# A change to a kernel

A Trainium2 kernel in Tile. Each change is traced through the code before it is run; then its result is given, and at the end why.

## The inputs

From the reference program:

~~~python
kernel_name = 'mk_prb_d2_jaxref_r4_18b752'
~~~

The reference program's inputs, by name, type and shape:

~~~text
L0_attn_x: float32 [8, 512, 256]
L0_attn_W_DKV: float32 [256, 64]
L0_attn_W_UK: float32 [64, 256]
L0_attn_W_UV: float32 [64, 256]
L0_attn_W_UQ: float32 [256, 256]
L0_attn_W_O: float32 [256, 256]
L0_ffn_w1_w: float32 [1024, 256]
L0_ffn_w1_s: float32 [1024]
L0_ffn_w2_w: float32 [1024, 256]
L0_ffn_w2_s: float32 [1024]
L0_ffn_h1_w: float32 [1024, 1024]
L0_ffn_h1_s: float32 [1024]
L0_ffn_h2_w: float32 [1024, 1024]
L0_ffn_h2_s: float32 [1024]
L0_ffn_w3_w: float32 [256, 1024]
L0_ffn_w3_s: float32 [256]
L1_attn_Wqkv: float32 [768, 256]
L1_attn_Wout: float32 [256, 256]
L1_attn_Wpos: float32 [16, 4]
L1_attn_coeffs: float32 [4, 101]
L1_ffn_controller: float32 [256, 16, 4]
L1_ffn_f1: float32 [256, 16, 4, 64]
L1_ffn_f2: float32 [16, 4, 64, 256]
L1_ffn_bias: float32 [16, 4, 64]
~~~

## The kernel

This version passes the check below. Parts that the changes do not touch are left out, as marked.

~~~python
from collections import deque
from contextlib import ExitStack
import numpy as np
import concourse.bass as bass
import concourse.tile as tile
from concourse import mybir
from concourse._compat import with_exitstack
from concourse.masks import make_identity
F32 = mybir.dt.float32
F32R = mybir.dt.float32r
I32 = mybir.dt.int32
BF16 = mybir.dt.bfloat16
AF = mybir.ActivationFunctionType
ALU = mybir.AluOpType
AX = mybir.AxisListType
PSUM = bass.MemoryType.PSUM
DRAM = bass.MemoryType.DRAM
P = 128
B, S, D = 8, 512, 256
NT = B * S // P
TPB = S // P
H, HD = 16, 16
LAT = 64
HID = 1024
NO = HID // P
NTAP, NFILT, RES = 101, 4, 128
ES, ESZ, NE = 64, 64, 16
SKEW = 896
BIG = 1e30
EPS = 1e-5
C_GM = 0
C_TIE = 8
C_REV = 24
C_CAUSAL = 152
C_ALL = 664
# ... lines 36 to 45 left out
    at = idx[None, :] - np.arange(NTAP)[:, None]
# ... lines 47 to 50 left out
def block_kernel(ctx: ExitStack, tc: tile.TileContext, a: dict, out: bass.AP):
    nc = tc.nc
    cpool = ctx.enter_context(tc.tile_pool(name="const", bufs=1))
    dram = ctx.enter_context(tc.tile_pool(name="dram", bufs=1, space=DRAM))
    turn = [0]
    def evacuate(dst, src):
        turn[0] ^= 1
        if turn[0]:
            nc.vector.tensor_copy(dst, src)
        else:
            nc.scalar.copy(dst, src)
    x = {}
    def fetch_x(pool, b, src, tag="x", to=x):
        to[b] = pool.tile([P, TPB, D], F32, tag=tag, name="x")
        nc.sync.dma_start(to[b], src[b * S : (b + 1) * S, :].rearrange("(t p) d -> p t d", p=P))
    def leave_x(b, dst):
        nc.sync.dma_start(dst[b * S : (b + 1) * S, :].rearrange("(t p) d -> p t d", p=P), x[b])
    x1d = dram.tile([B * S, D], F32, name="x1d")
    x2d = dram.tile([B * S, D], F32, name="x2d")
    xnd = dram.tile([B * P, 2 * S], F32, name="xnd")
    cst = cpool.tile([P, C_ALL], F32, name="cst")
    nc.scalar.dma_start(cst, a["cst"])
    ident = cpool.tile([P, P], F32, name="ident")
    make_identity(nc, ident)
    def load_k(pool, name, width, eng, k=D):
        t = pool.tile([P, k // P, width], F32, name=name)
        eng.dma_start(t, a[name].rearrange("(k p) n -> p k n", p=P))
        return t
    mv = cpool.tile([P, 2, NT, 2], F32, name="mv")
    rstd = cpool.tile([P, 2, NT], F32, name="rstd")
    power = cpool.tile([P, TPB], F32, name="power")
    nc.gpsimd.memset(power, -0.5)
    def norm_stats(layer, b, pool):
        for _ in norm_steps(layer, b, pool):
            pass
    def norm_steps(layer, b, pool):
        for t in range(TPB):
            st = pool.tile([P, 6], F32, tag="bn", name="bn")
            nc.vector.bn_stats(st, x[b][:, t, :])
            nc.vector.bn_aggr(mv[:, layer, b * TPB + t, :], st)
            if t % 2:
                yield
        ve = pool.tile([P, TPB], F32, tag="ve", name="ve")
        nc.vector.tensor_scalar_add(ve, mv[:, layer, b * TPB : (b + 1) * TPB, 1], EPS)
        yield
        r0 = pool.tile([P, TPB], F32, tag="r0", name="r0")
        nc.gpsimd.tensor_tensor(r0, ve, power, ALU.pow)
        yield
        r2 = pool.tile([P, TPB], F32, tag="r2", name="r2")
        nc.vector.tensor_mul(r2, r0, r0)
        nc.vector.tensor_mul(r2, r2, ve)
        nc.vector.tensor_scalar(r2, r2, -0.5, 1.5, ALU.mult, ALU.add)
        nc.vector.tensor_mul(rstd[:, layer, b * TPB : (b + 1) * TPB], r0, r2)
    def normalise(layer, b, t, dst, src=None):
        i = b * TPB + t
        nc.vector.tensor_scalar(
            dst, (x[b] if src is None else src)[:, t, :], mv[:, layer, i, 0:1], rstd[:, layer, i : i + 1], ALU.subtract, ALU.mult
        )
    def transpose_tiles(srcs, dst, psum, tag):
        for _ in transpose_steps(srcs, dst, psum, tag, evacuate):
            pass
    def transpose_steps(srcs, dst, psum, tag, evacuate):
        for i in range(0, len(srcs), 2):
            ps = psum.tile([P, 2, 2, P], F32, tag=tag, name="xT_ps")
            for j in range(2):
                for d in range(2):
                    nc.tensor.transpose(ps[:, d, j, :], srcs[i + j][:, d * P : (d + 1) * P], ident)
            yield
            evacuate(
                dst[:, :, i * P : (i + 2) * P],
                ps.rearrange("p d j q -> p d (j q)"),
            )
            yield
    ROW_M = 96
    def split(pool, ps, scale, dst):
        rows = dst.rearrange("(h l i) t -> l h i t", l=2, i=HD)
        hi = pool.tile([P, S], F32R, tag="hi", name="hi")
        nc.scalar.activation(hi, ps, AF.Copy, scale=scale)
        nc.sync.dma_start(rows[0], hi.bitcast(F32))
        yield
        lo = pool.tile([P, S], F32R, tag="lo", name="lo")
        nc.vector.scalar_tensor_tensor(lo, ps, scale, hi.bitcast(F32), ALU.mult, ALU.subtract)
        nc.sync.dma_start(rows[1], lo.bitcast(F32))
    ORDERED = {
        mybir.EngineType.PE,
# ... lines 136 to 140 left out
    def pause():
        for _ in range(2):
            yield
    class Attention:
        def __init__(self, st, causal, order, lag, stacks, bias_of, w_out, fetch, done, cn_bufs):
            self.eager = not causal
            self.late = 3 if causal else 1
            self.causal, self.order, self.lag, self.bias_of = causal, order, lag, bias_of
            self.w_out, self.fetch, self.done = w_out, fetch, done
            pool = lambda name, bufs, **k: st.enter_context(tc.tile_pool(name=name, bufs=bufs, **k))
            self.ps_s = pool("ps_s", 3 if causal else 2, space=PSUM)
            self.ps_t = pool("ps_t", 2 if causal else 3, space=PSUM)
            self.ps_c = pool("ps_c", 1, space=PSUM)
            self.ps_m = pool("ps_m", 2, space=PSUM)
            self.fixed = pool("stacks", 1)
            self.work = pool("aw", 2)
            self.pts = pool("pts", 3)
            self.prp = pool("prep", 2)
            self.cnp = pool("cn", cn_bufs)
            self.stacks = []
            for i in range(stacks):
                qs = self.fixed.tile([P, 4, S], F32R, name=f"qs{i}")
                ks = self.fixed.tile([P, 4, S], F32R, name=f"ks{i}")
                self.stacks.append((qs, ks))
            self.vst = []
            for i in range(2 if causal else 1):
                self.vst.append(self.fixed.tile([P, 4, TPB, 4, 2 * HD], F32, name=f"vst{i}"))
            self.qd = {b: dram.tile([2 * D, S], F32, name=f"qd{int(causal)}{b}") for b in range(B)}
            self.kd = {b: dram.tile([2 * D, S], F32, name=f"kd{int(causal)}{b}") for b in range(B)}
            self.vd = {b: dram.tile([P, 4 * S], F32, name=f"vd{int(causal)}{b}") for b in range(B)}
            self.jobs = {}
            self.cn = {}
            self.tasks = deque()
            self.spare = deque()
        def clear(self, i):
            qs, ks = self.stacks[i]
            nc.gpsimd.memset(qs[64:, :, :].bitcast(F32), 0.0)
            nc.gpsimd.memset(ks[64:, :, :].bitcast(F32), 0.0)
            nc.gpsimd.memset(ks[ROW_M : ROW_M + 2, :, :].bitcast(F32), -1.0)
            if i < len(self.vst):
                nc.gpsimd.memset(self.vst[i], 1.0)
        def keep_v(self, b, t, v_ps, copy=nc.vector.tensor_copy):
            copy(
                self.vst[b % len(self.vst)][:, :, t : t + 2, :, :HD].rearrange("p g j r e -> p j g r e"),
                v_ps.rearrange("p j (g r e) -> p j g r e", g=4, e=HD),
            )
        def leave_v(self, b):
            nc.sync.dma_start(self.vd[b], self.vst[b % len(self.vst)].rearrange("p g j r e -> p (g j r e)"))
        def load(self, t):
            if t >= len(self.order):
                return
            b, g = self.order[t]
            if 0 < t < len(self.stacks):
                self.clear(t)
            qs, ks = self.stacks[t % len(self.stacks)]
            rows = slice(g * 8 * HD, (g + 1) * 8 * HD)
            q = self.qd[b][rows, :].rearrange("(r p) t -> p r t", p=2 * HD)
            k = self.kd[b][rows, :].rearrange("(r p) t -> p r t", p=2 * HD)
            for i in range(2):
                nc.sync.dma_start(qs[32 * i : 32 * i + 32].bitcast(F32), q)
            nc.sync.dma_start(ks[0:32].bitcast(F32), k)
            nc.sync.dma_start(ks[32:48].bitcast(F32), k[16:32])
            nc.sync.dma_start(ks[48:64].bitcast(F32), k[0:16])
            v = self.work.tile([P, TPB, 4, 2 * HD], F32, tag="v", name="v", bufs=len(self.stacks) + 1)
            nc.sync.dma_start(v.rearrange("p j r e -> p (j r e)"), self.vd[b][:, g * S : (g + 1) * S])
            least = self.work.tile([P, TPB, 4], F32, tag="least", name="least", bufs=3)
            self.jobs[t] = {"qs": qs, "ks": ks, "v": v, "least": least, "p": {}}
        def first(self, s, r):
            t, c = divmod(s, 4)
            job = self.jobs[t]
            width = (c + 1) * P if self.causal else S
            n = max(width, 256)
            ps = self.ps_s.tile([P, S], F32, tag="s", name="s_ps")
            nc.tensor.matmul(
                ps[:, :n],
                lhsT=job["qs"][:ROW_M, r, c * P : (c + 1) * P],
                rhs=job["ks"][:ROW_M, r, :n],
                start=True,
                stop=True,
            )
            if self.causal:
                add = cst[:, C_CAUSAL + 384 - c * P : C_CAUSAL + S]
            else:
                add = self.bias_of(self.order[t][1], r, c)
            junk = self.work.tile([P, S], F32, tag="junk", name="junk")
            nc.vector.tensor_tensor_reduce(
                junk[:, :width], ps[:, :width], add, 1.0, 3e38, ALU.add, ALU.min, job["least"][:, c, r : r + 1]
            )
        def maxima(self, t):
            job = self.jobs[t]
            parts = self.work.tile([P, TPB, 2, 4], F32R, tag="parts", name="parts")
            nc.vector.tensor_copy(parts[:, :, 0, :], job["least"])
            nc.vector.tensor_tensor(parts[:, :, 1, :], job["least"], parts[:, :, 0, :].bitcast(F32), ALU.subtract)
            yield
            yield from pause()
            ps = self.ps_m.tile([8, S], F32, tag="m", name="m_ps")
# ... lines 237 to 241 left out
            rows = self.work.tile([8, S], F32R, tag="rows", name="rows", bufs=1)
            nc.scalar.copy(rows, ps)
            for part in range(2):
                nc.sync.dma_start(
                    job["qs"][ROW_M + part : ROW_M + part + 1].bitcast(F32), rows[4 * part : 4 * part + 4, :].bitcast(F32)
                )
            yield
        def second(self, n, r):
            t, j = divmod(n, 4)
            job = self.jobs[t]
            lo = j * P if self.causal else 0
            base = min(lo, 256)
            if r == 0:
                job["p"][j] = self.pts.tile([P, 4, S], F32, tag="pt", name="pt")
            pt = job["p"][j]
            pair = base == 256
            if not pair or r % 2 == 0:
                job["t"] = self.ps_t.tile([P, S], F32, tag="t", name="t_ps")
            ps = job["t"]
            at = 256 * (1 - r % 2) if pair else 0
            nc.tensor.matmul(
                ps[:, base - at : S - at],
                lhsT=job["ks"][:, r, j * P : (j + 1) * P],
                rhs=job["qs"][:, r, base:],
                start=True,
                stop=True,
            )
            if not self.causal:
                nc.vector.tensor_tensor(pt[:, r, :], ps, self.bias_of(self.order[t][1], r, j), ALU.add)
                nc.scalar.activation(pt[:, r, :], pt[:, r, :], AF.Exp, scale=-1.0)
            elif not pair:
                nc.scalar.activation(pt[:, r, lo:], ps[:, lo:], AF.Exp, scale=-1.0)
            elif r % 2:
                nc.scalar.activation(
                    pt[:, r - 1 : r + 1, lo:],
                    ps.rearrange("p (r q) -> p r q", r=2)[:, :, lo - 256 :],
                    AF.Exp,
                    scale=-1.0,
                )
            if self.causal and r == 3:
                nc.gpsimd.affine_select(
                    out=pt[:, :, lo : lo + P],
                    in_=pt[:, :, lo : lo + P],
                    pattern=[[0, 4], [1, P]],
                    compare_op=ALU.is_ge,
                    fill=0.0,
                    base=0,
                    channel_multiplier=-1,
                )
        def weigh(self, n):
            t, j = divmod(n, 4)
            job = self.jobs[t]
            lo = j * P if self.causal else 0
            if j == 0:
                job["ctx"] = self.ps_c.tile([P, S], F32, tag="c", name="ctx_ps")
            for r in range(4):
                nc.tensor.matmul(
                    job["ctx"][32 * r : 32 * r + 32, lo:],
                    lhsT=job["v"][:, j, r, :],
                    rhs=job["p"][j][:, r, lo:],
                    start=(j == 0),
                    stop=(j == 3),
                )
        def take(self, t):
            cx = self.work.tile([P, S], F32, tag="cx", name="cx")
            nc.scalar.copy(cx, self.jobs.pop(t)["ctx"])
            return self.finish(t, cx)
        def finish(self, t, cx):
            b, g = self.order[t]
            if g == 3 and self.fetch is not None:
                self.fetch(b)
            yield from pause()
            tp = self.ps_m.tile([P, TPB, P], F32, tag="m", name="tp_ps")
            for c in range(TPB):
                nc.tensor.transpose(tp[:, c, :], cx[:, c * P : (c + 1) * P], ident)
            yield True
            by_head = tp.rearrange("p c (r e) -> p c r e", e=2 * HD)
            inv = self.work.tile([P, TPB, 4], F32, tag="inv", name="inv")
            nc.vector.reciprocal(inv, by_head[:, :, :, HD])
            if b not in self.cn:
                self.cn[b] = self.cnp.tile([P, TPB, D], F32, tag="cn", name="cn")
            nc.vector.tensor_tensor(
                self.cn[b][:, :, g * 4 * HD : (g + 1) * 4 * HD].rearrange("p c (r e) -> p c r e", e=HD),
                by_head[:, :, :, :HD],
                inv.unsqueeze(3).to_broadcast([P, TPB, 4, HD]),
                ALU.mult,
            )
            yield
            if g < 3:
                return
            yield from pause()
            cn = self.cn.pop(b)
            cnT = self.work.tile([P, 2, S], F32, tag="cnT", name="cnT", bufs=1)
            for d in range(2):
                ps = self.ps_m.tile([P, S], F32, tag="m", name="ct_ps")
                for c in range(TPB):
                    nc.tensor.transpose(ps[:, c * P : (c + 1) * P], cn[:, c, d * P : (d + 1) * P], ident)
                yield True
                nc.scalar.copy(cnT[:, d, :], ps)
                yield
            yield from pause()
            for c in range(0, TPB, 2):
                ps = self.ps_m.tile([P, 2, D], F32, tag="m", name="o_ps")
                for i in range(2):
                    for d in range(2):
                        nc.tensor.matmul(
                            ps[:, i, :],
                            lhsT=cnT[:, d, (c + i) * P : (c + i + 1) * P],
                            rhs=self.w_out[:, d, :],
                            start=(d == 0),
                            stop=(d == 1),
                        )
                yield True
                nc.vector.tensor_add(x[b][:, c : c + 2, :], x[b][:, c : c + 2, :], ps)
                yield
            self.done(b)
        def run(self, extra):
            jobs = len(self.order)
            behind, urgent, held = deque(), deque(), [None]
            def advance(queue, n=1):
                for _ in range(n):
                    while queue:
                        try:
                            next(queue[0])
                            break
                        except StopIteration:
                            queue.popleft()
            def close():
                while held[0] or urgent or behind:
                    queue = held[0] or urgent or behind
                    try:
                        held[0] = queue if next(queue[0]) else None
                        return
                    except StopIteration:
                        queue.popleft()
                        held[0] = None
            extra(-1)
            advance(self.tasks, 6)
            self.clear(0)
            while self.tasks:
                advance(self.tasks)
            self.load(0)
            for n in range(-self.lag, 4 * jobs + 1):
                s = n + self.lag
                if s < 4 * jobs and s % 4 == 0:
                    extra(s // 4)
                if s < 4 * jobs and s % 4 == (0 if self.causal else 2):
                    if s // 4 % 4 == 3:
                        while self.tasks:
                            advance(self.tasks)
                    self.load(s // 4 + 1)
                for r in range(4):
                    if s < 4 * jobs:
                        self.first(s, r)
                    if 0 <= n < 4 * jobs:
                        self.second(n, r)
                    if r == self.late and 0 <= n - 1 < 4 * jobs:
                        self.weigh(n - 1)
                        if n % 4 == 0:
                            behind.append(self.take(n // 4 - 1))
                    close()
                    if self.eager:
                        advance(self.spare)
                        advance(self.tasks)
                    else:
                        advance(self.tasks or self.spare)
                if s < 4 * jobs and s % 4 == 3:
                    urgent.append(self.maxima(s // 4))
            while behind or urgent:
                close()
            while self.spare:
                advance(self.spare)
    def project(pool, psum, tag, lhs_of, rhs_of, nk, n_chunks, keep):
        for m in range(n_chunks):
            ps = psum.tile([P, S], F32, tag=tag, name="proj_ps")
            for k in range(nk):
                nc.tensor.matmul(ps, lhsT=lhs_of(k, m), rhs=rhs_of(k), start=(k == 0), stop=(k == nk - 1))
            yield
            yield from keep(m, ps)
            yield
    vbias = dram.tile([H, 2 * S], F32, name="vbias")
    with ExitStack() as layer0:
        wpool = layer0.enter_context(tc.tile_pool(name="ffw", bufs=1))
        scales = {}
        for name in ("s1", "s2", "sh1", "sh2"):
            scales[name] = wpool.tile([P, NO], F32, name=name)
            nc.gpsimd.dma_start(scales[name], a[name])
        s3 = wpool.tile([P, D], F32, name="s3")
        nc.gpsimd.dma_start(s3, a["s3"].partition_broadcast(P))
        ffw = (("w1T", D, HID), ("w2T", D, HID), ("h1T", HID, HID), ("h2T", HID, HID), ("w3T", HID, D))
        copied = {n: dram.tile([k, w], F32, name=f"{n}_c") for n, k, w in ffw}
        somed = dram.tile([P, 1], I32, name="somed")
        flag = wpool.tile([1, 1], I32, name="flag")
        def look_at_weights(pool):
            bits = pool.tile([P, HID], I32, name="bits")
            nc.vector.memset(bits, 0)
            behind = None
            for n, k, w in ffw:
                rows = HID // w
                for r in range(0, k // P, rows):
                    st = pool.tile([P, rows, w], F32, tag="st", name="st", bufs=2)
                    at = slice(r * P, (r + rows) * P)
                    if behind is not None:
                        nc.vector.tensor_tensor(bits, bits, behind, ALU.bitwise_or)
                    nc.sync.dma_start(st, a[n][at, :].rearrange("(k p) n -> p k n", p=P))
# ... lines 447 to 450 left out
            some = pool.tile([P, 1], I32, name="some")
# ... lines 452 to 454 left out
            row = pool.tile([1, P], I32, name="row")
            nc.sync.dma_start(row, somed.rearrange("p o -> o p"))
            yield
            nc.vector.tensor_reduce(flag, row, AX.X, ALU.max)
            yield
        with ExitStack() as st:
            qkvw = st.enter_context(tc.tile_pool(name="qkvw", bufs=1))
            wdkv = load_k(qkvw, "wdkv", LAT, nc.scalar)
            wuq = load_k(qkvw, "wuq", D, nc.scalar)
            wuk = qkvw.tile([LAT, D], F32, name="wuk")
            nc.scalar.dma_start(wuk, a["wuk"])
            wuv = qkvw.tile([LAT, D], F32, name="wuv")
            nc.scalar.dma_start(wuv, a["wuv"])
            wo = load_k(qkvw, "wo", D, nc.scalar)
            xpool = st.enter_context(tc.tile_pool(name="x0", bufs=4))
            sp = st.enter_context(tc.tile_pool(name="setup", bufs=1))
            looks = look_at_weights(sp)
            coef = sp.tile([NFILT, NTAP], F32, name="coef")
            nc.gpsimd.dma_start(coef, a["coeffs"])
            wpos = sp.tile([NFILT, H], F32, name="wpos")
            nc.gpsimd.dma_start(wpos, a["wposT"])
            def bias_by_distance():
                t_ps = att.ps_m.tile([NTAP, H], F32, tag="m", name="t_ps")
                nc.tensor.matmul(t_ps, lhsT=coef, rhs=wpos, start=True, stop=True)
                yield
                taps = sp.tile([NTAP, H], F32, name="taps")
                nc.vector.tensor_scalar_mul(taps, t_ps, -1.0)
                yield
                for i in range(2):
                    half = slice(i * S, (i + 1) * S)
                    ramp = sp.tile([NTAP, S], F32, tag="ramp", name="ramp")
                    nc.gpsimd.dma_start(ramp, a["ramp"][:, half])
                    vb_ps = att.ps_m.tile([H, S], F32, tag="m", name="vb_ps")
                    nc.tensor.matmul(vb_ps, lhsT=taps, rhs=ramp, start=True, stop=True)
                    yield
                    vb = sp.tile([H, S], F32, tag="vb", name="vb")
                    evacuate(vb, vb_ps)
                    nc.gpsimd.dma_start(vbias[:, half], vb)
                    yield
            def prep0(b):
                pool, psum = att.prp, att.ps_m
                yield from norm_steps(0, b, pool)
                xn = [pool.tile([P, D], F32, tag="xn", name="xn", bufs=4) for _ in range(TPB)]
                for t in range(TPB):
                    normalise(0, b, t, xn[t])
                    if t % 2:
                        yield
                yield from pause()
                xnT = pool.tile([P, 2, S], F32, tag="xnT", name="xnT")
                for i in range(0, TPB, 2):
                    yield from transpose_steps(xn[i : i + 2], xnT[:, :, i * P : (i + 2) * P], psum, "m", evacuate)
                nc.sync.dma_start(xnd[b * P : (b + 1) * P, :], xnT.rearrange("p k n -> p (k n)"))
                yield from pause()
                c_ps = psum.tile([LAT, S], F32, tag="m", name="c_ps")
                for k in range(2):
                    nc.tensor.matmul(c_ps, lhsT=wdkv[:, k, :], rhs=xnT[:, k, :], start=(k == 0), stop=(k == 1))
                ckv = pool.tile([LAT, S], F32, tag="ckv", name="ckv")
                yield
                evacuate(ckv, c_ps)
                yield
                yield from project(
                    pool, psum, "m", lambda k, m: wuq[:, k, m * P : (m + 1) * P], lambda k: xnT[:, k, :], 2, 2,
                    lambda m, ps: split(pool, ps, -(HD**-0.5), att.qd[b][2 * m * P : 2 * (m + 1) * P, :]),
                )
                yield from project(
                    pool, psum, "m", lambda k, m: wuk[:, m * P : (m + 1) * P], lambda k: ckv, 1, 2,
                    lambda m, ps: split(pool, ps, 1.0, att.kd[b][2 * m * P : 2 * (m + 1) * P, :]),
                )
                for t in range(0, TPB, 2):
                    v_ps = psum.tile([P, 2, D], F32, tag="m", name="v_ps")
                    for j in range(2):
                        nc.tensor.matmul(
                            v_ps[:, j, :], lhsT=ckv[:, (t + j) * P : (t + j + 1) * P], rhs=wuv, start=True, stop=True
                        )
                    yield
                    att.keep_v(b, t, v_ps)
                    yield
                att.leave_v(b)
            def extra0(t):
                if t < 0:
                    fetch_x(xpool, 0, a["x"])
                    fetch_x(xpool, 1, a["x"])
                    att.tasks.append(prep0(0))
                    return
                if t % 4 == 0 and t // 4 + 1 < B:
                    att.tasks.append(prep0(t // 4 + 1))
                if t % 4 == 3 and t // 4 + 2 < B:
                    fetch_x(xpool, t // 4 + 2, a["x"])
                if t == 3:
                    att.spare.append(bias_by_distance())
                if t % 4:
                    next(looks, None)
            att = Attention(
                st, True, [(b, g) for b in range(B) for g in range(4)], 7, 4, None, wo, None, lambda b: leave_x(b, x1d), 2
            )
            with tc.manual_schedule(engines=ORDERED):
                att.run(extra0)
                assert next(looks, None) is None
        def feed_forward(fast):
            WT = F32R if fast else F32
            with ExitStack() as st:
                wp = st.enter_context(tc.tile_pool(name="ffm", bufs=1))
                xin = st.enter_context(tc.tile_pool(name="ffx", bufs=2))
                hid = st.enter_context(tc.tile_pool(name="hid", bufs=2))
                tmp = st.enter_context(tc.tile_pool(name="fft", bufs=2))
                ps_f = st.enter_context(tc.tile_pool(name="ps_f", bufs=6, space=PSUM))
                ps_o = st.enter_context(tc.tile_pool(name="ps_o", bufs=2, space=PSUM))
                xT = {}
                def fetch(b):
                    xT[b] = xin.tile([P, 2, S], F32, tag="xT", name="xT")
                    nc.sync.dma_start(xT[b].rearrange("p k n -> p (k n)"), xnd[b * P : (b + 1) * P, :])
                    fetch_x(xin, b, x1d)
                fetch(0)
                ws = {}
                for n, k, w in ffw:
                    ws[n] = wp.tile([P, k // P, w], WT, name=f"{n}_m")
                    src = (copied[n] if fast else a[n]).rearrange("(k p) n -> p k n", p=P)
                    dst = ws[n].bitcast(F32) if fast else ws[n]
                    for q in range(0, k // P, 2):
                        nc.sync.dma_start(dst[:, q : q + 2, :], src[:, q : q + 2, :])
                def parts(t, k, value):
                    if not fast:
                        return
                    nc.vector.tensor_copy(t[0][:, k, :], value)
                    nc.vector.tensor_tensor(t[1][:, k, :], value, t[0][:, k, :].bitcast(F32), ALU.subtract)
                def hidden(n):
                    if fast:
                        return [hid.tile([P, n, S], F32R, tag=f"h{n}{i}", name=f"h{n}{i}") for i in range(2)]
                    return [hid.tile([P, n, S], F32, tag=f"h{n}", name=f"h{n}")]
                def product(ps, pairs):
                    for i, (l, r) in enumerate(pairs):
                        nc.tensor.matmul(ps, lhsT=l, rhs=r, start=(i == 0), stop=(i == len(pairs) - 1))
                for b in range(B):
# ... lines 588 to 596 left out
                    def place(t, o):
                        return tmp.tile([P, S], F32, tag="hf", name="hf") if fast else t[0][:, o, :]
                    for o in range(NO):
                        cols = slice(o * P, (o + 1) * P)
                        gate = ps_f.tile([P, S], F32, tag="f", name="gate")
                        product(gate, [(ws["w1T"][:, k, cols], p[:, k, :]) for k in range(2) for p in xs])
                        val = ps_f.tile([P, S], F32, tag="f", name="val")
                        product(val, [(ws["w2T"][:, k, cols], p[:, k, :]) for k in range(2) for p in xs])
                        sg = tmp.tile([P, S], F32, tag="sg", name="sg")
# ... lines 606 to 609 left out
                    for w, sc in (("h1T", "sh1"), ("h2T", "sh2")):
                        hb = hidden(NO)
                        for o in range(NO):
                            cols = slice(o * P, (o + 1) * P)
                            ps = ps_f.tile([P, S], F32, tag="f", name="hid_ps")
# ... lines 615 to 619 left out
                    for t in range(TPB):
                        rows = slice(t * P, (t + 1) * P)
                        ps = ps_o.tile([P, D], F32, tag="o", name="ffo")
                        product(ps, [(p[:, k, rows], ws["w3T"][:, k, :]) for k in range(NO) for p in ha])
                        y = tmp.tile([P, D], F32, tag="y", name="y")
# ... lines 625 to 633 left out
    x3d = dram.tile([B * S, D], F32, name="x3d")
    xn1d = dram.tile([B * S, D], F32, name="xn1d")
    with ExitStack() as st:
        lpool = st.enter_context(tc.tile_pool(name="l1", bufs=1))
        xpool = st.enter_context(tc.tile_pool(name="x1", bufs=1))
        bpool = st.enter_context(tc.tile_pool(name="bias", bufs=1))
        wqkv = load_k(lpool, "wqkvT", 3 * D, nc.scalar)
        wout = load_k(lpool, "woutT", D, nc.scalar)
        bias = {}
        def build_bias(heads):
            w = SKEW // 2
            halves = [(h, i) for h in heads for i in range(2)]
            skewed = deque()
            def read(h, i):
                sk = bpool.tile([P, w], F32, tag="sk", name="sk", bufs=3)
                row = vbias[h : h + 1, i * w : i * w + 1]
                nc.sync.dma_start(sk, bass.AP(row.tensor, row.offset, [[1, P], [1, w]]))
                skewed.append(sk)
            for at in halves[:2]:
                read(*at)
            yield
            for n, (h, i) in enumerate(halves):
                if n + 2 < len(halves):
                    read(*halves[n + 2])
                if i == 0:
                    bias[h] = bpool.tile([P, SKEW], F32, name=f"bias{h}")
                ps = att1.ps_m.tile([P, w], F32, tag="m", name="b_ps")
                nc.tensor.matmul(ps, lhsT=cst[:, C_REV : C_REV + P], rhs=skewed.popleft(), start=True, stop=True)
                nc.scalar.copy(bias[h][:, i * w : (i + 1) * w], ps)
                yield
        def prep1(b):
            pool, psum = att1.prp, att1.ps_m
            xn = pool.tile([P, TPB, D], F32, tag="xn", name="xn", bufs=1)
            for t in range(TPB):
                normalise(1, b, t, xn[:, t, :], x_in.pop(b) if t == TPB - 1 else x_in[b])
                if t % 2:
                    yield
            nc.sync.dma_start(xn1d[b * S : (b + 1) * S, :].rearrange("(t p) d -> p t d", p=P), xn)
            yield
            yield from pause()
            xt = pool.tile([P, 2, S], F32, tag="xt", name="xt", bufs=1)
            for i in range(0, TPB, 2):
                yield from transpose_steps(
                    [xn[:, i + j, :] for j in range(2)], xt[:, :, i * P : (i + 2) * P], psum, "m", nc.scalar.copy
                )
            yield from pause()
            for kind, dst, scale in ((0, att1.qd, -(HD**-0.5)), (1, att1.kd, 1.0)):
                yield from project(
                    pool,
                    psum,
                    "m",
                    lambda k, m: wqkv[:, k, kind * D + m * P : kind * D + (m + 1) * P],
                    lambda k: xt[:, k, :],
                    2,
                    2,
                    lambda m, ps: split(pool, ps, scale, dst[b][2 * m * P : 2 * (m + 1) * P, :]),
                )
            for t in range(0, TPB, 2):
                v_ps = psum.tile([P, 2, D], F32, tag="m", name="v_ps")
                for j in range(2):
                    for k in range(2):
                        nc.tensor.matmul(
                            v_ps[:, j, :],
                            lhsT=xt[:, k, (t + j) * P : (t + j + 1) * P],
                            rhs=wqkv[:, k, 2 * D : 3 * D],
                            start=(k == 0),
                            stop=(k == 1),
                        )
                yield
                att1.keep_v(b, t, v_ps, nc.scalar.copy)
                yield
            att1.leave_v(b)
        x_in = {}
        def extra1(t):
            if t < 0:
                fetch_x(xpool, 0, x2d, "in", x_in)
                att1.tasks.append(build_bias(range(4)))
                att1.tasks.append(prep1(0))
                return
            if t == 0:
                fetch_x(xpool, 1, x2d, "in", x_in)
            if t < 3:
                att1.spare.append(build_bias(range(4 * t + 4, 4 * t + 8)))
            if t % 4 == 0 and t // 4 + 1 < B:
                att1.tasks.append(prep1(t // 4 + 1))
            if t % 4 == 3 and t // 4 + 2 < B:
                fetch_x(xpool, t // 4 + 2, x2d, "in", x_in)
        att1 = Attention(
            st,
            False,
            [(b, g) for b in range(B) for g in range(4)],
            6,
            3,
            lambda g, r, c: bias[4 * g + r][:, (TPB - 1 - c) * P : (TPB - 1 - c) * P + S],
            wout,
            lambda b: fetch_x(xpool, b, x2d),
# ... lines 730 to 732 left out
        with tc.manual_schedule(engines=ORDERED):
            att1.run(extra1)
    NG = 64
    TT = 8
    NQ = 4
    QS = ES // NQ
    with ExitStack() as st:
        fpool = st.enter_context(tc.tile_pool(name="experts", bufs=1))
        xpool = st.enter_context(tc.tile_pool(name="x", bufs=B))
        work = st.enter_context(tc.tile_pool(name="mw", bufs=2))
        one = st.enter_context(tc.tile_pool(name="mw1", bufs=1))
        ps_a = st.enter_context(tc.tile_pool(name="ps_a", bufs=2, space=PSUM))
        ps_b = st.enter_context(tc.tile_pool(name="ps_b", bufs=6, space=PSUM))
        ctrl = load_k(fpool, "ctrl", ES, nc.scalar)
        fbias = fpool.tile([P, ES // 2], F32, name="fbias")
        nc.scalar.dma_start(fbias, a["fbias"])
        f1, f2 = [], []
        for qd in range(NQ):
            t1 = fpool.tile([P, 2, QS * ESZ], F32, tag=f"f1_{qd}", name=f"f1_{qd}")
            nc.sync.dma_start(
                t1, a["f1"][:, qd * QS * ESZ : (qd + 1) * QS * ESZ].rearrange("(k p) n -> p k n", p=P)
            )
            f1.append(t1)
            t2 = fpool.tile([P, QS // 2, D], F32, tag=f"f2_{qd}", name=f"f2_{qd}")
            nc.sync.dma_start(
                t2, a["f2"][qd * QS * ESZ : (qd + 1) * QS * ESZ, :].rearrange("(r p) n -> p r n", p=P)
            )
            f2.append(t2)
        def tok(ch, tt):
            return ch * 2 + tt // TPB, tt % TPB
        def route(ch):
            perm_ps = ps_a.tile([P, TT, ES], F32, tag="a", name="perm_ps")
            for i in range(2):
                xt = one.tile([P, 2, S], F32, tag="xt", name="xt")
                transpose_tiles([xn1[2 * ch + i][:, t, :] for t in range(TPB)], xt, ps_a, "a")
                l_ps = ps_b.tile([ES, S], F32, tag="b", name="l_ps")
# ... lines 769 to 772 left out
                lg = work.tile([ES, S // NE, NE], F32, tag="lg", name="lg")
# ... lines 774 to 779 left out
                top = work.tile([ES, S // NE], F32, tag="top", name="top")
                nc.vector.tensor_reduce(top, lg, AX.X, ALU.max)
                won = work.tile([ES, S // NE, NE], F32, tag="won", name="won")
# ... lines 783 to 790 left out
            perm = work.tile([P, TT, ES], F32, tag="perm", name="perm")
            evacuate(perm, perm_ps)
            return perm
        def gather(ch, qd, perm):
            sel = work.tile([P, 2, QS, NG], F32, tag="sel", name="sel")
            permT = work.tile([P, TT, P], F32, tag="permT", name="permT")
            for t0 in range(0, TT, 4):
                pt_ps = ps_a.tile([P, 4, P], F32, tag="a", name="pmT_ps")
                for t1 in range(t0, t0 + 4, 2):
                    g_ps = ps_b.tile([P, 2, 2, P], F32, tag="b", name="g_ps")
                    for j in range(2):
                        tt = t1 + j
                        b, t = tok(ch, tt)
                        bd = work.tile([P, 8, QS], F32, tag="bd", name="bd", bufs=4)
# ... lines 805 to 826 left out
        def up(qd, sel):
            u_ps = ps_b.tile([P, QS // 2, NG], F32, tag="b", name="u_ps")
# ... lines 829 to 838 left out
            inner = work.tile([P, QS // 2, NG], F32, tag="inner", name="inner")
# ... lines 840 to 847 left out
        def combine(ch, qd, inner, permT):
            down = work.tile([P, 2, NG, QS], F32, tag="down", name="down")
            for d in range(2):
                d_ps = [ps_b.tile([P, QS // 2, NG], F32, tag="b", name="d_ps") for _ in range(2)]
# ... lines 852 to 865 left out
            for t1 in range(0, TT, 2):
                i_ps = ps_b.tile([P, 2, D], F32, tag="b", name="i_ps")
# ... lines 868 to 874 left out
                rows = work.tile([P, 2, D], F32, tag="rows", name="rows")
                evacuate(rows, i_ps)
                y_ps = ps_b.tile([P, 2, D], F32, tag="b", name="y_ps")
# ... lines 878 to 888 left out
        for b in range(B):
            xn1[b] = fpool.tile([P, TPB, D], F32, tag=f"xn{b}", name=f"xn1_{b}")
# ... lines 891 to 903 left out
def kernel(**inputs):
# ... lines 905 to 907 left out
    def columns(v):
        return v.reshape(-1, P).T
# ... lines 910 to 940 left out
    for name, v in laid.items():
        v = np.ascontiguousarray(v)
        arrays[f"in_{name}"] = v
        args[name] = nc.dram_tensor(f"in_{name}", v.shape, mybir.dt.from_np(v.dtype), kind="ExternalInput").ap()
    out = nc.dram_tensor("out_0", (B * S, D), F32, kind="ExternalOutput").ap()
# ... lines 946 to 950 left out
~~~

## The check

Each version is built for the chip and then run in the instruction-level simulator with its race detector on. The run must end, and the outputs must be finite and agree with the reference within bounds. A version can fail by a data race, a semaphore race, a deadlock, NaN or inf, wrong values, a read of memory that it has not written, or a refusal by the build. The simulator fills memory that was never written with NaN and refuses most reads of bytes that still belong to an earlier tile. Tile gives a tile its slot at its first write; tiles of one tag take their slots in the order in which the code first writes them, while other ready work may be reordered; a deadlock over slots is found when the kernel is built. The race detector takes semaphore waits and drains, with what follows from them, as order. Queue order serves between TensorE's matmuls and transposes, except in the row-tile case below; on another engine it does not order a compute instruction's write after an earlier compute instruction's read, whatever the distance. It also counts as data races, when nothing orders them, two engines on one PSUM bank and 32-partition quadrant, reads included; two matmuls from different row tiles of one tiling mode into one bank and quadrant; and two Pool instructions in which different Q7 cores both read or both write the same 16 partitions, the cores being counted from each operand's start partition. A wait on an engine's compute instruction covers its earlier compute instructions. Most reads of SBUF or PSUM bytes last written under another tensor's name are refused, padding included.

## Change 1, to the kernel above

~~~diff
--- before.py
+++ after.py
@@ -144,7 +144,7 @@
     class Attention:
         def __init__(self, st, causal, order, lag, stacks, bias_of, w_out, fetch, done, cn_bufs):
             self.eager = not causal
-            self.late = 3 if causal else 1
+            self.late = (1, 3) if causal else (2, 0)
             self.causal, self.order, self.lag, self.bias_of = causal, order, lag, bias_of
             self.w_out, self.fetch, self.done = w_out, fetch, done
             pool = lambda name, bufs, **k: st.enter_context(tc.tile_pool(name=name, bufs=bufs, **k))
@@ -163,13 +163,13 @@
                 ks = self.fixed.tile([P, 4, S], F32R, name=f"ks{i}")
                 self.stacks.append((qs, ks))
             self.vst = []
-            for i in range(2 if causal else 1):
+            for i in range(2):
                 self.vst.append(self.fixed.tile([P, 4, TPB, 4, 2 * HD], F32, name=f"vst{i}"))
             self.qd = {b: dram.tile([2 * D, S], F32, name=f"qd{int(causal)}{b}") for b in range(B)}
             self.kd = {b: dram.tile([2 * D, S], F32, name=f"kd{int(causal)}{b}") for b in range(B)}
-            self.vd = {b: dram.tile([P, 4 * S], F32, name=f"vd{int(causal)}{b}") for b in range(B)}
             self.jobs = {}
             self.cn = {}
+            self.taken = set()
             self.tasks = deque()
             self.spare = deque()
         def clear(self, i):
@@ -180,12 +180,11 @@
             if i < len(self.vst):
                 nc.gpsimd.memset(self.vst[i], 1.0)
         def keep_v(self, b, t, v_ps, copy=nc.vector.tensor_copy):
+            assert b < len(self.vst) or (b - len(self.vst), 3) in self.taken
             copy(
                 self.vst[b % len(self.vst)][:, :, t : t + 2, :, :HD].rearrange("p g j r e -> p j g r e"),
                 v_ps.rearrange("p j (g r e) -> p j g r e", g=4, e=HD),
             )
-        def leave_v(self, b):
-            nc.sync.dma_start(self.vd[b], self.vst[b % len(self.vst)].rearrange("p g j r e -> p (g j r e)"))
         def load(self, t):
             if t >= len(self.order):
                 return
@@ -201,10 +200,8 @@
             nc.sync.dma_start(ks[0:32].bitcast(F32), k)
             nc.sync.dma_start(ks[32:48].bitcast(F32), k[16:32])
             nc.sync.dma_start(ks[48:64].bitcast(F32), k[0:16])
-            v = self.work.tile([P, TPB, 4, 2 * HD], F32, tag="v", name="v", bufs=len(self.stacks) + 1)
-            nc.sync.dma_start(v.rearrange("p j r e -> p (j r e)"), self.vd[b][:, g * S : (g + 1) * S])
             least = self.work.tile([P, TPB, 4], F32, tag="least", name="least", bufs=3)
-            self.jobs[t] = {"qs": qs, "ks": ks, "v": v, "least": least, "p": {}}
+            self.jobs[t] = {"qs": qs, "ks": ks, "v": self.vst[b % len(self.vst)][:, g], "least": least, "p": {}}
         def first(self, s, r):
             t, c = divmod(s, 4)
             job = self.jobs[t]
@@ -267,8 +264,12 @@
                 stop=True,
             )
             if not self.causal:
-                nc.vector.tensor_tensor(pt[:, r, :], ps, self.bias_of(self.order[t][1], r, j), ALU.add)
-                nc.scalar.activation(pt[:, r, :], pt[:, r, :], AF.Exp, scale=-1.0)
+                bias = self.bias_of(self.order[t][1], r, j)
+                if r == 0 or (r == 1 and n % 2):
+                    nc.vector.tensor_tensor(pt[:, r, :], ps, bias, ALU.add)
+                else:
+                    nc.scalar.copy(pt[:, r, :], ps)
+                    nc.gpsimd.tensor_tensor(pt[:, r, :], pt[:, r, :], bias, ALU.add)
             elif not pair:
                 nc.scalar.activation(pt[:, r, lo:], ps[:, lo:], AF.Exp, scale=-1.0)
             elif r % 2:
@@ -288,6 +289,9 @@
                     base=0,
                     channel_multiplier=-1,
                 )
+        def exp(self, n, half):
+            pt = self.jobs[n // 4]["p"][n % 4][:, 2 * half : 2 * half + 2, :]
+            nc.scalar.activation(pt, pt, AF.Exp, scale=-1.0)
         def weigh(self, n):
             t, j = divmod(n, 4)
             job = self.jobs[t]
@@ -303,6 +307,7 @@
                     stop=(j == 3),
                 )
         def take(self, t):
+            self.taken.add(self.order[t])
             cx = self.work.tile([P, S], F32, tag="cx", name="cx")
             nc.scalar.copy(cx, self.jobs.pop(t)["ctx"])
             return self.finish(t, cx)
@@ -381,7 +386,8 @@
             while self.tasks:
                 advance(self.tasks)
             self.load(0)
-            for n in range(-self.lag, 4 * jobs + 1):
+            after, slot = self.late
+            for n in range(-self.lag, 4 * jobs + after):
                 s = n + self.lag
                 if s < 4 * jobs and s % 4 == 0:
                     extra(s // 4)
@@ -395,13 +401,16 @@
                         self.first(s, r)
                     if 0 <= n < 4 * jobs:
                         self.second(n, r)
-                    if r == self.late and 0 <= n - 1 < 4 * jobs:
-                        self.weigh(n - 1)
-                        if n % 4 == 0:
-                            behind.append(self.take(n // 4 - 1))
+                    if not self.causal and r % 2 == 0 and 0 <= n - 1 < 4 * jobs:
+                        self.exp(n - 1, r // 2)
+                    if r == slot and 0 <= n - after < 4 * jobs:
+                        self.weigh(n - after)
+                        if (n - after) % 4 == 3:
+                            behind.append(self.take((n - after) // 4))
                     close()
                     if self.eager:
-                        advance(self.spare)
+                        if held[0] is None:
+                            advance(self.spare)
                         advance(self.tasks)
                     else:
                         advance(self.tasks or self.spare)
@@ -491,6 +500,7 @@
                     evacuate(vb, vb_ps)
                     nc.gpsimd.dma_start(vbias[:, half], vb)
                     yield
+            ckvs = {}
             def prep0(b):
                 pool, psum = att.prp, att.ps_m
                 yield from norm_steps(0, b, pool)
@@ -508,7 +518,7 @@
                 c_ps = psum.tile([LAT, S], F32, tag="m", name="c_ps")
                 for k in range(2):
                     nc.tensor.matmul(c_ps, lhsT=wdkv[:, k, :], rhs=xnT[:, k, :], start=(k == 0), stop=(k == 1))
-                ckv = pool.tile([LAT, S], F32, tag="ckv", name="ckv")
+                ckv = ckvs[b] = pool.tile([LAT, S], F32, tag="ckv", name="ckv")
                 yield
                 evacuate(ckv, c_ps)
                 yield
@@ -520,6 +530,8 @@
                     pool, psum, "m", lambda k, m: wuk[:, m * P : (m + 1) * P], lambda k: ckv, 1, 2,
                     lambda m, ps: split(pool, ps, 1.0, att.kd[b][2 * m * P : 2 * (m + 1) * P, :]),
                 )
+            def values0(b):
+                psum, ckv = att.ps_m, ckvs.pop(b)
                 for t in range(0, TPB, 2):
                     v_ps = psum.tile([P, 2, D], F32, tag="m", name="v_ps")
                     for j in range(2):
@@ -529,15 +541,17 @@
                     yield
                     att.keep_v(b, t, v_ps)
                     yield
-                att.leave_v(b)
             def extra0(t):
                 if t < 0:
                     fetch_x(xpool, 0, a["x"])
                     fetch_x(xpool, 1, a["x"])
                     att.tasks.append(prep0(0))
+                    att.tasks.append(values0(0))
                     return
                 if t % 4 == 0 and t // 4 + 1 < B:
                     att.tasks.append(prep0(t // 4 + 1))
+                if t % 4 == 2 and t // 4 + 1 < B:
+                    att.tasks.append(values0(t // 4 + 1))
                 if t % 4 == 3 and t // 4 + 2 < B:
                     fetch_x(xpool, t // 4 + 2, a["x"])
                 if t == 3:
@@ -661,6 +675,7 @@
                 nc.tensor.matmul(ps, lhsT=cst[:, C_REV : C_REV + P], rhs=skewed.popleft(), start=True, stop=True)
                 nc.scalar.copy(bias[h][:, i * w : (i + 1) * w], ps)
                 yield
+        xts = {}
         def prep1(b):
             pool, psum = att1.prp, att1.ps_m
             xn = pool.tile([P, TPB, D], F32, tag="xn", name="xn", bufs=1)
@@ -671,7 +686,7 @@
             nc.sync.dma_start(xn1d[b * S : (b + 1) * S, :].rearrange("(t p) d -> p t d", p=P), xn)
             yield
             yield from pause()
-            xt = pool.tile([P, 2, S], F32, tag="xt", name="xt", bufs=1)
+            xt = xts[b] = pool.tile([P, 2, S], F32, tag="xt", name="xt", bufs=1)
             for i in range(0, TPB, 2):
                 yield from transpose_steps(
                     [xn[:, i + j, :] for j in range(2)], xt[:, :, i * P : (i + 2) * P], psum, "m", nc.scalar.copy
@@ -688,6 +703,8 @@
                     2,
                     lambda m, ps: split(pool, ps, scale, dst[b][2 * m * P : 2 * (m + 1) * P, :]),
                 )
+        def values1(b):
+            psum, xt = att1.ps_m, xts.pop(b)
             for t in range(0, TPB, 2):
                 v_ps = psum.tile([P, 2, D], F32, tag="m", name="v_ps")
                 for j in range(2):
@@ -702,13 +719,13 @@
                 yield
                 att1.keep_v(b, t, v_ps, nc.scalar.copy)
                 yield
-            att1.leave_v(b)
         x_in = {}
         def extra1(t):
             if t < 0:
                 fetch_x(xpool, 0, x2d, "in", x_in)
                 att1.tasks.append(build_bias(range(4)))
                 att1.tasks.append(prep1(0))
+                att1.tasks.append(values1(0))
                 return
             if t == 0:
                 fetch_x(xpool, 1, x2d, "in", x_in)
@@ -716,6 +733,8 @@
                 att1.spare.append(build_bias(range(4 * t + 4, 4 * t + 8)))
             if t % 4 == 0 and t // 4 + 1 < B:
                 att1.tasks.append(prep1(t // 4 + 1))
+            if t % 4 == 2 and t // 4 + 1 < B:
+                att1.tasks.append(values1(t // 4 + 1))
             if t % 4 == 3 and t // 4 + 2 < B:
                 fetch_x(xpool, t // 4 + 2, x2d, "in", x_in)
         att1 = Attention(
~~~

### Trace

1. The hunks in order.
 - `self.late` becomes a pair: `(1, 3)` causal, `(2, 0)` otherwise.
 - `vst` has two tiles in both layers. `vd` goes; `taken` is new.
 - `keep_v` gains an assert, and `leave_v` goes.
 - `load` drops the `v` tile and its DMA; `job["v"]` is a view of `vst`.
 - `second`, non-causal: some bias adds move to an ACT copy plus a Pool add, and the Exp leaves.
 - `exp(n, half)` is new and works on two `r` at once.
 - `take` records the job.
 - `run`: the loop runs to `4 * jobs + after`, calls `exp`, moves `weigh`/`take`, and guards `spare` with `held[0] is None`.
 - `prep0`/`prep1` split off `values0`/`values1`, which use `ckvs`/`xts` and are queued at `t % 4 == 2`.

2. Space. One `vst` is 4*4*4*32*4 = 8192 bytes per partition. Layer 1 gains 8192 and loses `v` at 2048 bytes with 4 bufs, also 8192: net zero. Layer 0 loses 5*2048. PSUM pools are unchanged at 2+3+1+2 = 8 banks. Closed.

3. Causal pair. With after=1, slot=3, `weigh(n - 1)` falls at r=3, as with the old `late = 3`. `(n-1) % 4 == 3` is `n % 4 == 0`, and `(n-1)//4` equals `n//4 - 1` there. The loop bound is also the same.

4. Who writes `vst` before `weigh` reads it? Columns `:HD` come from `keep_v`, and the rest hold 1.0 from `clear`. `clear(0)` follows `advance(self.tasks, 6)`. Those six steps fall in `norm_steps`/`prep0` (layer 0) or in `build_bias` (9 yields, layer 1), so no `keep_v` precedes it. `clear(1)` sits in `load(1)`, at s=0 or s=2. `values(1)` is queued by `extra(2)` at s=8. So no memset wipes values and no ones column is missing. The view `vst[...][:, g]` has shape [P, TPB, 4, 32], and `[:, j, r, :]` gives [128, 32], as the old tile did.

5. Can `keep_v(b)` overwrite values still to be read, or trip the assert? Job (b-2, 3) is t=4b-5, and its last `weigh` has n-after = 16b-17.
 - Causal: n=16b-16, s=16b-9.
 - Layer 1: n=16b-15, s=16b-9.
 - `values(b)` is queued at t=4b-2, that is s=16b-8, one step later.
 For b=2 that is 23 against 24; for b=7, 103 against 104. The assert holds, and every PE read of the old bytes is traced before the copy, so Tile sees the write after the reads. The tile is the same `vst`, under one name.

6. Are the values there in time? Tasks are drained at `s // 4 % 4 == 3`, at s=16b-4 (causal) or s=16b-2. The first `weigh` of b has n-after=16b, so s=16b+8 in both layers (16b+1+7 and 16b+2+6). The queue is FIFO: `prep` for b sits ahead of `values` for b, so `ckvs.pop(b)` and `xts.pop(b)` find their entries. The `xt` slot (bufs=1) is read by `values1(b)` before `prep1(b+1)`, queued at s=16b, writes again. `ckv` has the pool's two slots and the same order. Closed.

7. The new path in `second`. `nc.scalar.copy(pt[:, r, :], ps)` reads PSUM on ACT, which is legal. The Pool add has `pt` and `bias` as operands, both F32 SBUF [128, 512] from partition 0, so the Trainium skill's ban on GpSimd touching PSUM is kept. Each core works its own 16 partitions, in place. For even n, r=0 takes DVE and r=1,2,3 take ACT+Pool; for odd n, r=0,1 take DVE. Every `r` gets its bias exactly once, and the sum is formed from the same fp32 terms.

8. Is Exp applied once, after all adds? At step n, r=0, `exp(n-1, 0)` covers r 0,1; at r=2, `exp(n-1, 1)` covers r 2,3. All four adds of n-1 were traced in step n-1. `weigh(n-2)` at step n, r=0 comes after `exp(n-2, 1)` at step n-1, r=2. These are RAW dependencies on one tile, which Tile tracks across ACT, Pool and PE.

9. `pt` slots, bufs=3. Step n, r=0 first writes tile n inside `second`, before `weigh(n-2)`. Tiles n-1 and n-2 are live; tile n-3 was weighed at step n-1, r=0. Three slots suffice, and the wait points back in program order. With n=10: live 8, 9, 10; tile 7 was read at step 9. No cycle.

10. Ends. Layer 1 has 32 jobs and n runs to 129. `exp(127)` runs at n=128 and `weigh(127)` at n=129, r=0, followed by `take(31)`. Does a pop break `exp`? `take(t)` is at n=4t+5, when `exp` asks for job (4t+4)//4 = t+1. At n=4t+4 both halves of the last tile run, before the pop. `ps_c` with one buffer: the next j=0 weigh is at n=4t+6, after the copy at 4t+5.

11. `ps_m` has two buffers. A closer holds at most one tile, marked by `yield True` in `finish`; a task holds at most one. `build_bias` allocates, fills and copies with no yield between. With `held[0]` None it and a task make two; with it set, the spare is skipped. So the guard removes a third claimant. `values*` keeps one `v_ps` across a yield, in the same queue as `prep`. In layer 0 `bias_by_distance` has six yields, starts at s=12 once tasks are drained, and has 16 turns before `prep0(2)` at s=16. No three-way hold.

12. Does the guard delay a bias beyond its use? `build_bias` of four heads needs nine `next` calls and has 16 turns. Heads 4-7 build in s=0..3 with no closer active. Heads 8-11 build in s=4..7 beside `maxima(0)`. Heads 12-15 build in s=8..11 beside `maxima(1)` and, from s=11, `finish(0)`, which holds for one turn. The printed code of `maxima` has few yields; lines 237 to 241 are left out, but more than seven turns would have to be lost. The three printed yields plus `pause` leave small room for that. Job t+1 reads its bias at s=4t+4, after the build.

13. Is `maxima(t)` traced before `second(4t, 0)` reads rows 96-97? It is appended after s=4t+3, and the second comes at s=4t+6, so 8 closes remain. Around five are needed. `take` now starts `finish` at s%4=3, r=0: two pause turns, the transposes with `yield True` at r=2, and the release at r=3. Nothing is held when the new urgent entry arrives. An older g=3 remainder can hold one turn, which makes six of 8. Closed as far as the printed lines show.

14. Other slots. `cx` has two buffers, and its reader is the third `next` of `finish`. A g=3 finish plus one `maxima` takes about 22 closes against 16 per job, so the next one starts a few turns late, still far before the second next `take`. `fetch`, `cn` and `x[b]` stay sequential in `behind`. `x_in` for b+2 is fetched at t=4b+3, long after `prep1(b+1)` normalised.

15. Removed DMAs. `vd` has no remaining printed reader. The `v` load ordered only its own tile, and PE now waits on the ACT/DVE copies and the Pool memset instead.

16. Weighing. No fault was found. The riskiest new access is `keep_v(b)` overwriting the `vst` that (b-2, 3) reads directly. It is closed by `if t % 4 == 2 and t // 4 + 1 < B` placing it at s=16b-8, after the take at s=16b-9. The forecast is a pass, with residual doubt over the left-out lines of `maxima`.

Verdict before the run: it passes the check (chance of passing: 88 in 100).

### Result

The version passed the check. It also gave the right result on a Trainium2 chip.

## Why change 1 passed

A near version deadlocked:

~~~text
DeadlockException: Deadlock detected!
Tile b_ps_14125 (needed by I-14126, InstMatmult from kernel.py::674) is waiting for a slot of tag 'm' of pool 'ps_m' (bufs=2); all of that tag's slots are held by m_ps_14117, v_ps_14104.
If the tiles on a line above must be live at the same time, raise bufs= for their tag or give some of them another tag.
  line 964, in kernel: with tile.TileContext(nc) as tc:
~~~

From that version to this one:

~~~diff
--- before.py
+++ after.py
@@ -410,5 +410,6 @@
                     close()
                     if self.eager:
-                        advance(self.spare)
+                        if held[0] is None:
+                            advance(self.spare)
                         advance(self.tasks)
                     else:
~~~

Three generators share the two `ps_m` slots of tag `m` in layer 1: the closer, `tasks` and `spare`. `build_bias` needs a slot within one `next`. A closer's `yield True` sets `held[0]`, and a task can keep `v_ps` across its `yield`. The line `if held[0] is None:` stops `spare` from asking for a third.

The printed counts give a likely meeting point. `maxima(1)` enters `urgent` after s=7; at s=8 its first three turns are the `parts` yield and the two of `pause()`, and the fourth, r=3, allocates `m_ps`. `values1(1)`, queued at s=8, allocates `v_ps` at r=0, copies at r=1 and allocates again at r=2. At r=3 the order is `close()`, `spare`, `tasks`. The unguarded `spare`, there `build_bias(range(12, 16))`, asks for `b_ps` before `keep_v` frees `v_ps`.

The message names this trio: `b_ps_14125` waits, `m_ps_14117` and `v_ps_14104` hold. It does not print the step or batch. The releasing `keep_v` comes later in the same traced order: its copy is on ACT, behind the bias copy that needs `b_ps`, and `tc.manual_schedule(engines=ORDERED)` keeps each listed engine in that order, so the build finds a cycle. The waiting and holding tiles come from the message, the order from `manual_schedule`. That `maxima` yields a true value while it holds `m_ps` is likely, since those lines are left out.

The trace in hindsight. The forecast was right. Step 11 decided it: a closer and a task fill both slots, and the guard removes the third claimant, as the near version's message confirms. It did not locate the meeting at s=8, r=3.

Step 12 miscounts: "The three printed yields plus `pause`"; `maxima` prints two plain yields plus `yield from pause()`. The margin of seven turns, 16 less nine, is counted correctly.

Steps 11, 12 and 13 lean on the left-out lines of `maxima`: whether it marks its hold, and how many turns it takes. The passing build and the right result on the chip settle that doubt for this version.

To carry over. When work moves between interleaved generators that share one PSUM tag, count per turn, in call order, every generator that can hold or request a slot, and check that a guard skips the extra one while the others hold.
